# Rework of the second layer's segment-sum: one window loop per edge group on VectorE and TensorE, with shared one-hot buffers and running-count semaphores

A Trainium2 kernel in raw Bass, reviewed for correctness before it was run.

## The reference

~~~python
import numpy as np
import jax
import jax.numpy as jnp
def _softmax(x, axis=-1):
    return jax.nn.softmax(x, axis=axis)
def _gelu(x):
    return jax.nn.gelu(x, approximate=True)
def _silu(x):
    return jax.nn.silu(x)
def _sigmoid(x):
    return jax.nn.sigmoid(x)
def _layernorm(x, axis=-1, eps=1e-05):
    m = jnp.mean(x, axis=axis, keepdims=True)
    v = jnp.var(x, axis=axis, keepdims=True)
    return (x - m) / jnp.sqrt(v + eps)
def _scatter_add(tgt, idx, src, axis=0):
    return tgt.at[idx].add(src)
def _segment_sum(src, seg, n):
    return jax.ops.segment_sum(src, seg, n)
kernel_name = 'mk_gnn_preln_d2_gnn_r8_bb2b6b'
def setup_inputs(seed: int=0):
    np.random.seed(seed)
    _w = jnp.asarray
    def _rec_inputs():
        import jax
        import jax.numpy as jnp
        _gk = jax.random.key(seed)
        x = -0.0003713 + 1 * jax.random.normal(jax.random.fold_in(_gk, 1), (6250, 128), jnp.float32)
        src = jax.random.randint(jax.random.fold_in(_gk, 2), (200000,), 0, 6250, jnp.int32)
        dst = jnp.minimum((6250 * jax.random.uniform(jax.random.fold_in(_gk, 3), (200000,)) ** 2.0).astype(jnp.int32), 49999)
        _o = jnp.argsort(dst, stable=True)
        src = src[_o]
        dst = dst[_o]
        edge_attr_64 = -7.08334e-05 + 0.999895 * jax.random.normal(jax.random.fold_in(_gk, 11), (200000, 64), jnp.float32)
        return (x, src, dst, edge_attr_64)
    x, src, dst, edge_attr_64 = _rec_inputs()
    def _L0_gnn_setup():
        import jax, jax.numpy as jnp
        import numpy as np
        N_NODES = 12500
        def gcn_conv(x, edge_index, W, b):
            n = x.shape[0]
            h = x @ W
            loops = jnp.arange(n, dtype=edge_index.dtype)
            src = jnp.concatenate([edge_index[0], loops])
            dst = jnp.concatenate([edge_index[1], loops])
            ones = jnp.ones(src.shape[0], dtype=h.dtype)
            deg = jax.ops.segment_sum(ones, dst, num_segments=n)
            dinv = jnp.where(deg > 0, jax.lax.rsqrt(deg), 0.0)
            norm = dinv[src] * dinv[dst]
            msg = h[src] * norm[:, None]
            out = jax.ops.segment_sum(msg, dst, num_segments=n)
            return out + b
        key = jax.random.key(seed)
        k1, k2, k3, k4, k5, k6 = jax.random.split(key, 6)
        num_feat, hidden, out_dim = (128, 64, 128)
        x = jax.random.normal(k1, (N_NODES, num_feat), dtype=jnp.float32)
        edge_index = jax.random.randint(k2, (2, 400000), 0, N_NODES, dtype=jnp.int32)
        s1 = 1.0 / np.sqrt(num_feat)
        s2 = 1.0 / np.sqrt(hidden)
        W1 = jax.random.uniform(k3, (num_feat, hidden), jnp.float32, -s1, s1)
        b1 = jnp.zeros((hidden,), jnp.float32)
        W2 = jax.random.uniform(k4, (hidden, out_dim), jnp.float32, -s2, s2)
        b2 = jnp.zeros((out_dim,), jnp.float32)
        return {'x': x, 'edge_index': edge_index, 'W1': W1, 'b1': b1, 'W2': W2, 'b2': b2}
    _L0_gnn_all = _L0_gnn_setup()
    _L0_gnn_in = {k: v for k, v in _L0_gnn_all.items() if k in ('W1', 'b1', 'W2', 'b2')}
    del _L0_gnn_all
    def _L1_gnn_setup():
        import jax, jax.numpy as jnp
        import numpy as np
        N_NODES = 6250
        N_EDGES = 75000
        HIDDEN = 128
        N_RBF = 64
        key = jax.random.key(seed)
        ks = jax.random.split(key, 12)
        s = 1.0 / np.sqrt(HIDDEN)
        sr = 1.0 / np.sqrt(N_RBF)
        return {'h': jax.random.normal(ks[0], (N_NODES, HIDDEN), dtype=jnp.float32), 'rbf': jax.random.normal(ks[1], (N_EDGES, N_RBF), dtype=jnp.float32), 'edge_index': jax.random.randint(ks[2], (2, N_EDGES), 0, N_NODES, dtype=jnp.int64), 'We1': jax.random.uniform(ks[3], (N_RBF, HIDDEN), jnp.float32, -sr, sr), 'be1': jax.random.uniform(ks[4], (HIDDEN,), jnp.float32, -sr, sr), 'We2': jax.random.uniform(ks[5], (HIDDEN, HIDDEN), jnp.float32, -s, s), 'be2': jax.random.uniform(ks[6], (HIDDEN,), jnp.float32, -s, s), 'Wlin': jax.random.uniform(ks[7], (HIDDEN, HIDDEN), jnp.float32, -s, s), 'Wn1': jax.random.uniform(ks[8], (HIDDEN, HIDDEN), jnp.float32, -s, s), 'bn1': jax.random.uniform(ks[9], (HIDDEN,), jnp.float32, -s, s), 'Wn2': jax.random.uniform(ks[10], (HIDDEN, HIDDEN), jnp.float32, -s, s), 'bn2': jax.random.uniform(ks[11], (HIDDEN,), jnp.float32, -s, s)}
    _L1_gnn_all = _L1_gnn_setup()
    _L1_gnn_in = {k: v for k, v in _L1_gnn_all.items() if k in ('We1', 'be1', 'We2', 'be2', 'Wlin', 'Wn1', 'bn1', 'Wn2', 'bn2')}
    del _L1_gnn_all
    return {'x': x, 'src': src, 'dst': dst, 'edge_attr_64': edge_attr_64, 'L0_gnn_W1': _L0_gnn_in['W1'], 'L0_gnn_b1': _L0_gnn_in['b1'], 'L0_gnn_W2': _L0_gnn_in['W2'], 'L0_gnn_b2': _L0_gnn_in['b2'], 'L1_gnn_We1': _L1_gnn_in['We1'], 'L1_gnn_be1': _L1_gnn_in['be1'], 'L1_gnn_We2': _L1_gnn_in['We2'], 'L1_gnn_be2': _L1_gnn_in['be2'], 'L1_gnn_Wlin': _L1_gnn_in['Wlin'], 'L1_gnn_Wn1': _L1_gnn_in['Wn1'], 'L1_gnn_bn1': _L1_gnn_in['bn1'], 'L1_gnn_Wn2': _L1_gnn_in['Wn2'], 'L1_gnn_bn2': _L1_gnn_in['bn2']}
def reference(x, src, dst, edge_attr_64, L0_gnn_W1, L0_gnn_b1, L0_gnn_W2, L0_gnn_b2, L1_gnn_We1, L1_gnn_be1, L1_gnn_We2, L1_gnn_be2, L1_gnn_Wlin, L1_gnn_Wn1, L1_gnn_bn1, L1_gnn_Wn2, L1_gnn_bn2):
    import jax
    import jax.numpy as jnp
    def _L0_gnn_ref(x, edge_index, W1, b1, W2, b2):
        import jax, jax.numpy as jnp
        import numpy as np
        N_NODES = 12500
        def gcn_conv(x, edge_index, W, b):
            n = x.shape[0]
            h = x @ W
            loops = jnp.arange(n, dtype=edge_index.dtype)
            src = jnp.concatenate([edge_index[0], loops])
            dst = jnp.concatenate([edge_index[1], loops])
            ones = jnp.ones(src.shape[0], dtype=h.dtype)
            deg = jax.ops.segment_sum(ones, dst, num_segments=n)
            dinv = jnp.where(deg > 0, jax.lax.rsqrt(deg), 0.0)
            norm = dinv[src] * dinv[dst]
            msg = h[src] * norm[:, None]
            out = jax.ops.segment_sum(msg, dst, num_segments=n)
            return out + b
        h = gcn_conv(x, edge_index, W1, b1)
        h = jax.nn.relu(h)
        out = gcn_conv(h, edge_index, W2, b2)
        return out
    def _L1_gnn_ref(h, rbf, edge_index, We1, be1, We2, be2, Wlin, Wn1, bn1, Wn2, bn2):
        import jax, jax.numpy as jnp
        import numpy as np
        N_NODES = 6250
        N_EDGES = 75000
        HIDDEN = 128
        N_RBF = 64
        src, dst = (edge_index[0], edge_index[1])
        w = jax.nn.silu(rbf @ We1 + be1) @ We2 + be2
        m = w * (h[src] @ Wlin)
        agg = jax.ops.segment_sum(m, dst, num_segments=h.shape[0])
        out = jax.nn.silu(agg @ Wn1 + bn1) @ Wn2 + bn2
        return h + out
    edge_index = jnp.stack([src, dst])
    h = jnp.maximum(_layernorm(x, axis=-1), 0.0)
    x = x + _L0_gnn_ref(h, edge_index, L0_gnn_W1, L0_gnn_b1, L0_gnn_W2, L0_gnn_b2)
    h = jnp.maximum(_layernorm(x, axis=-1), 0.0)
    x = x + _L1_gnn_ref(h, edge_attr_64, edge_index, L1_gnn_We1, L1_gnn_be1, L1_gnn_We2, L1_gnn_be2, L1_gnn_Wlin, L1_gnn_Wn1, L1_gnn_bn1, L1_gnn_Wn2, L1_gnn_bn2)
    return x
_drawn_inputs = setup_inputs
def setup_inputs(seed=0):
    import zlib
    import numpy as np
    out = dict(_drawn_inputs(seed))
    spreads = {'L0_gnn_b1': (0.0, 0.1), 'L0_gnn_b2': (0.0, 0.1)}
    factors = {'L1_gnn_bn1': 5.571}
    for name, (base, spread) in spreads.items():
        noise = np.random.default_rng([zlib.crc32(name.encode()), seed]).standard_normal(out[name].shape)
        drawn = base * np.exp(spread * noise) if base else spread * noise
        out[name] = jnp.asarray(drawn.astype(out[name].dtype))
    for name, factor in factors.items():
        out[name] = (out[name] * factor).astype(out[name].dtype)
    return out
~~~

## The kernel before

This version passed the check below.

Parts that the change does not touch are left out, as marked.

~~~python
import concourse.bass as bass
from concourse import mybir
from contextlib import ExitStack
fp32 = mybir.dt.float32
bf16 = mybir.dt.bfloat16
int32 = mybir.dt.int32
ALU = mybir.AluOpType
ACT = mybir.ActivationFunctionType
AX = mybir.AxisListType
P = 128
N_NODES, N_EDGES = 6250, 200000
F, HID, RBF = 128, 64, 64
NB = -(-N_NODES // P)
LAST_ROWS = N_NODES - (NB - 1) * P
W = 16
NW = NB * P // W
WB = P // W
WC = W * NB
CB = 7
CHUNKS = NB // CB
RB = 4
BATCHES = NB // RB
T = 2
Q = 4
U = Q * T
GE = P * U
G = -(-N_EDGES // GE)
RING = 4
ITERS = G // RING
HALVES = -(-G // P)
FULL1 = N_EDGES // GE - P
EVEN1 = FULL1 // 16 * 16
TAIL = N_EDGES - (P + FULL1) * GE
G1 = G - P
NC = G * U
UNITS = NC
UCOLS = -(-UNITS // P)
LAST_UNITS = UNITS - (UCOLS - 1) * P
FULL_TAIL = TAIL // P
HEAD = 2 * T
TESTS = 8
EXACT = 256
LOW = P // 2
HIGH = NB * P // LOW
PAD_DST = NB * P - 1
PARTS = 3
TW = PARTS * HID
EPS = 1e-5
# ... lines 49 to 51 left out
def gnn_kernel(nc, x, src, dst, edge_attr, W1, b1, W2, b2, We1, be1, We2, be2, Wlin, Wn1, bn1, Wn2, bn2, out):
    ctx = ExitStack()
    with ctx:
        def sb(name, shape, dt):
            return ctx.enter_context(nc.sbuf_tensor(name, shape, dt))
        def sem(name):
            return ctx.enter_context(nc.semaphore(name))
        gcn_table = [nc.dram_tensor(f"gcn_table{i}", (NB * P, TW), bf16, kind="Internal").ap() for i in range(2)]
        adjacency = nc.dram_tensor("adjacency", (NB, P, WB * WC), bf16, kind="Internal").ap()
        lin_table = nc.dram_tensor("lin_table", (NB * P, F), fp32, kind="Internal").ap()
# ... lines 62 to 90 left out
        ACOLS = NB * P + P
# ... lines 92 to 98 left out
        ADJ = 2 * WB * WC
        shared1 = sb("shared1", [P, 2 * ADJ // 4], fp32)
        shared2 = sb("shared2", [P, 2 * ADJ // 4], fp32)
        S3 = 3 * NC + 16
        shared3 = sb("shared3", [P, S3], fp32)
        def part(mem, at, n, dt=fp32):
            v = mem[:, at:at + n]
            return v if dt is fp32 else v.bitcast(dt)
        def halves(v):
            return v.rearrange("p (k e) -> p k e", k=HALVES)
        RAW = HALVES * GE
        raw_d = halves(part(shared1, 0, RAW, int32))
        raw_s = halves(part(shared1, RAW, RAW, int32))
        raw_f = halves(part(shared1, 2 * RAW, RAW))
        dst_i = part(shared1, RAW, NC, int32)
        tmp_i = part(shared1, 0, NC, int32)
        pre = agg
        HOT = TESTS * NW // 2 + WC + P
        adj = [part(m, i * ADJ // 4, ADJ // 4, bf16) for m in (shared1, shared2) for i in range(2)]
        sq = part(shared3, 0, RB * F).rearrange("p (b f) -> p b f", f=F)
        hch_in = part(shared3, RB * F, RB * HID).rearrange("p (b c) -> p b c", b=RB)
        bt = [part(shared3, RB * (F + HID + i * P), RB * P).rearrange("p (b q) -> p b q", q=P) for i in range(2)]
        dlo = part(shared2, CB * F, NC // 2, bf16)
        dhi = part(shared2, CB * F + NC // 2, NC // 2, bf16)
        idx_all = sb("idx_all", [P, NC], int32)
        dst_f = sb("dst_f", [P, NC], fp32)
        KC = NC + 4
        keys = [part(shared3, 0, KC), part(shared3, S3 - KC, KC)]
        src_lo = part(shared3, KC, KC // 2, bf16)
        um_i = sb("um_i", [P, 2, HALVES * U], int32)
        um_f = sb("um_f", [P, 2, HALVES * U], fp32)
# ... lines 130 to 142 left out
        LATE = CHUNKS - 2
# ... lines 144 to 149 left out
        most = sb("most", [P, 1], fp32)
        over_f = sb("over_f", [1, 1], fp32)
        over_i = sb("over_i", [1, 1], int32)
        bounds = sb("bounds", [1, 2 * HALVES * P], int32)
        idx = sb("idx", [P, RING, U], int32)
        gat_w = part(shared2, 0, RING * U * F)
        gat = gat_w.rearrange("p (s u f) -> p s u f", s=RING, u=U)
        gat_b = gat_w.bitcast(bf16).rearrange("p (s c) -> p s c", s=RING)
        ea = part(shared2, RING * U * F, RING * U * RBF).rearrange("p (s c) -> p s c", s=RING)
        HIST_AT = ((pre, HOT), (shared2, CB * F + NC + (CHUNKS - LATE) * CB * F))
        hist_lo = [part(m, at + i * LOW * U // 2, LOW * U // 2, bf16).rearrange("p (q d t) -> p q d t", q=Q, t=T)
                   for m, at in HIST_AT for i in range(2)]
        hist_hi = [part(m, at + LOW * U + i * HIGH * U // 2, HIGH * U // 2, bf16).rearrange("p (q d t) -> p q d t", q=Q, t=T)
                   for m, at in HIST_AT for i in range(2)]
        hot_b = part(shared3, 0, P * U // 2, bf16).rearrange("p (d u) -> p d u", u=U)
        dl_b = sb("dl_b", [P, U], bf16)
        dl_f = sb("dl_f", [P, U], fp32)
        hot_f = [part(m, at, U * P).rearrange("p (u d) -> p u d", u=U)
                 for m, at in ((shared3, 0), (shared1, 8 * F), (shared1, 8 * F + U * P))]
        ea_t = part(shared3, U * P, 4 * P)
        act_t = part(shared3, U * P + 4 * P, 8 * P).rearrange("p (h e) -> p h e", h=2)
        msgs = [part(m, at, 8 * F).rearrange("p (h i f) -> p h i f", h=2, i=4)
                for m, at in ((shared3, U * P + 12 * P), (shared1, 0))]
        c0 = sb("c0", [P, CB, F], fp32)
        c1 = sb("c1", [P, CB, F], fp32)
        hch = sb("hch", [P, CB, F], fp32)
        hid = [c0, hch]
        HC = T * WC // 2
        LO = P * T // 2
        head_words = [m[:, :, :].rearrange("p b f -> p (b f)")[:, 0:HC] for m in (c0, hch)] + \
                     [part(shared2, i * HC, HC) for i in range(2)]
        head_col = [[head_words[2 * i + j].bitcast(bf16).rearrange("p (t c) -> p t c", t=T) for j in range(2)] for i in range(2)]
        loop_words = [sb("loop0", [P, HC + LO], fp32)[:, :], part(shared2, 2 * HC, HC + LO)]
        loop_col = [v[:, 0:HC].bitcast(bf16).rearrange("p (t c) -> p t c", t=T) for v in loop_words]
        loop_lo = [v[:, HC:HC + LO].bitcast(bf16).rearrange("p (d t) -> p d t", t=T) for v in loop_words]
        base_row = loop_words[0][0:1, 0:HALVES * P]
        ones_row = loop_words[0][0:1, HALVES * P:HALVES * P + P]
# ... lines 187 to 189 left out
        CHT = 3 * NC - CB * P
        assert CHT >= max(2 * NC, U * P + 12 * P + 8 * F)
        cht = part(shared3, CHT, CB * P).rearrange("p (b q) -> p b q", q=P)
        st = sb("st", [P, 4, CB], fp32)
        pa = ctx.enter_context(nc.psum_tensor("pa", [P, 2, 512], fp32))
        pb = ctx.enter_context(nc.psum_tensor("pb", [P, 2, 512], fp32))
        pc = ctx.enter_context(nc.psum_tensor("pc", [P, 512], fp32))
        pd = ctx.enter_context(nc.psum_tensor("pd", [P, 512], fp32))
        pe_iota = ctx.enter_context(nc.psum_tensor("pe_iota", [P, 512], fp32))
        pf = ctx.enter_context(nc.psum_tensor("pf", [P, 512], fp32))
# ... lines 200 to 210 left out
        mlp_out = [pc, pd]
        lin_sums = [pc[:, 0:P], pf[:, 0:P]]
        base_ps = pf[:, 0:HALVES * P]
        row_ps = pc[0:1, :]
# ... lines 215 to 266 left out
        tm_ready = sem("tm_ready")
        hi_ready = sem("hi_ready")
        rest_ready = sem("rest_ready")
        mid_ready = sem("mid_ready")
        split_ready = [sem(f"split_ready{i}") for i in range(2)]
        table_stored = [sem(f"table_stored{i}") for i in range(2)]
        out_stored = sem("out_stored")
        rows_free = sem("rows_free")
        class Pass:
            def __init__(self, n):
                self.idx_ready = sem(f"{n}_idx_ready")
                self.gathered = [sem(f"{n}_gathered{s}") for s in range(RING)]
                self.rows_used = sem(f"{n}_rows_used")
                self.hot = sem(f"{n}_hot")
                self.summed = sem(f"{n}_summed")
                self.added = sem(f"{n}_added")
        gcn = [Pass("gcn0"), Pass("gcn1")]
        lin = Pass("lin")
        more_hot = sem("more_hot")
        more_summed = sem("more_summed")
        more_added = sem("more_added")
        base_in = sem("base_in")
        base_out = sem("base_out")
        ea_loaded = [sem(f"ea_loaded{s}") for s in range(RING)]
        ea_clean = sem("ea_clean")
        ea_turned = sem("ea_turned")
        ea_out = sem("ea_out")
        hid_mm = sem("hid_mm")
        hid_act = sem("hid_act")
        w_mm = sem("w_mm")
        msg_ready = sem("msg_ready")
        passed = sem("passed")
        shared_free = sem("shared_free")
        N_W = 17
        N_POOL = 13
        block = ctx.enter_context(nc.Block())
        TABLE_HALVES = [slice(0, (NB + 1) // 2), slice((NB + 1) // 2, NB)]
        def part_of(i):
            return slice(i * HID, (i + 1) * HID)
        def window_spans(eng, regs, b):
            eng.load(regs, windows[0:1, bass.ds(b, 1), :, :].rearrange("a b m w -> a (b m w)"))
        def odd_pair(eng, lead, start, first, end):
            eng.reg_alu(lead, end, first, ALU.subtract)
            eng.reg_add(lead, lead, 1)
            eng.reg_alu(lead, lead, T, ALU.bitwise_and)
            eng.reg_add(start, first, lead)
        def bank_rows(n, k, q):
            return row_banks[n][2 * k + q // 4][0:1, (q % 4) * P:(q % 4) * P + (G1 if k else P)]
        def group_span(eng, regs, g):
            eng.load(regs, bounds[0:1, bass.ds(g * 2, 2)])
        def group_blocks(eng, regs, g):
            group_span(eng, regs, g)
            eng.reg_alu(regs[0], regs[0], 7, ALU.arith_shift_right)
            eng.reg_add(regs[1], regs[1], P - 1)
            eng.reg_alu(regs[1], regs[1], 7, ALU.arith_shift_right)
            return eng.snap(regs[0], min_val=0, max_val=NB - 1), eng.snap(regs[1], min_val=1, max_val=NB)
        @block.sync
        def _(sp):
# ... lines 325 to 335 left out
            def row(v, n):
                return v.rearrange("(a n) -> a n", a=1).to_broadcast([n, v.shape[0]])
            loads = [(w1_sb[:, :], W1), (w2_sb[:, :], W2), (we1_sb[0:RBF, :], We1), (we1_sb[RBF:2 * RBF, :], We1),
                     (we2_sb[:, :], We2), (wlin_sb[:, :], Wlin), (wn1_sb[:, :], Wn1), (wn2_sb[:, :], Wn2),
# ... lines 340 to 346 left out
            def store_adj(b, i):
                sp.wait_ge(win_out, (b + 1) * WB + 2)
                sp.dma_start(adjacency[bass.ds(b, 1), :, :].rearrange("a p c -> p (a c)"), adj[i]).then_inc(adj_stored[i], 16)
            store_adj(0, 0)
            with sp.Fori(0, NB // 2) as it:
                store_adj(it * 2 + 1, 1)
                store_adj(it * 2 + 2, 0)
            sp.wait_ge(over_ready, 1)
            over = sp.alloc_register("over_sp")
            sp.load(over, over_i[0:1, 0:1])
            def store_table(i):
# ... lines 358 to 362 left out
            with sp.Else():
                def load_adj(b, i):
                    sp.dma_start(adj[i], adjacency[bass.ds(b, 1), :, :].rearrange("a p c -> p (a c)")).then_inc(adj_loaded[i], 16)
                sp.wait_ge(adj_stored[0], 16 * (NB // 2 + 1) + 1)
                sp.wait_ge(adj_stored[1], 16 * (NB // 2) + 1)
# ... lines 368 to 406 left out
        def _(pool):
# ... lines 408 to 426 left out
            def gather(ps, table, dest, s):
                for j in range(U):
                    pool.indirect_dma_start(
                        out=dest(s, j), out_offset=None, in_=table,
                        in_offset=bass.IndirectOffsetOnAxis(ap=idx[:, s, j:j + 1], axis=0)).then_inc(ps.gathered[s], 16)
            def edge_pass(ps, table, dest, used, per):
                for s in range(RING):
# ... lines 434 to 450 left out
            with pool.Fori(0, BATCHES) as k:
                pool.wait_ge(ln2.out, k + 1)
                pool.sem_inc(passed, 1)
                pool.dma_start(rows[:, bass.ds(k * RB, RB), :], c1[:, 0:RB, :]).then_inc(ln2.stored, 16)
                pool.wait_ge(ln2.stored, k * 16 + 16)
                pool.sem_inc(rows_free, 1)
# ... lines 457 to 461 left out
        def _(act):
# ... lines 463 to 512 left out
            def next_idx(ps, g, s):
                act.activation(idx[:, s, :], idx_all[:, bass.ds(g * U, U)], ACT.Copy).then_inc(ps.idx_ready, 1)
            def first_idx(ps):
                for s in range(RING):
# ... lines 517 to 529 left out
            def build_block(b, i, k, stored, first=False):
                if not first:
                    act.wait_ge(adj_stored[i], stored + 1)
                for w in range(WB):
                    n = b * WB + w
                    act.wait_ge(head_used[1], n + 3)
                    act.activation(adj[i][:, w * WC:(w + 1) * WC].rearrange("p (h c) -> p h c", h=2),
                                   win_ps[w % 2][:, :, 0:WC // 2], ACT.Copy,
                                   accum_out=counts[:, bass.ds(n, 1)]).then_inc(win_out, 1)
                    if w == 1 and not first:
                        act.wait_ge(key_used[1 - i], k + 1)
# ... lines 541 to 634 left out
        def _(dve):
# ... lines 636 to 662 left out
            step(dve.tensor_copy(mm_f[:, :], mm_i[:, :]))
            dve.tensor_scalar(mm_f[:, HALVES:2 * HALVES], mm_f[:, HALVES:2 * HALVES], 1.0, None, ALU.add).then_inc(mm_ready, 1)
            dve.wait_ge(row_ready, 1)
            dve.tensor_copy(bounds[:, :].rearrange("a (g m) -> a m g", m=2), row_ps.rearrange("a (m g) -> a m g", m=2)).then_inc(bounds_ready, 1)
# ... lines 667 to 686 left out
            step(dve.memset(src_lo[:, NC:KC], 0.0))
            dve.scalar_tensor_tensor(keys[0][:, 0:NC], dst_f[:, :], float(NB), tmp_i, ALU.mult, ALU.add).then_inc(shared_free, 1)
            dve.sem_inc(key_ready[0], 1)
            dve.wait_ge(shared_free, 1)
# ... lines 691 to 715 left out
            for n in range(2):
# ... lines 717 to 719 left out
                if n == 0:
                    dve.tensor_scalar(to, of, float(UNITS - HEAD), None, ALU.min).then_inc(windows_ready, 1)
                else:
                    dve.tensor_scalar(to, of, -float(HEAD), 0.0, ALU.add, ALU.max).then_inc(windows_ready, 1)
            dve.wait_ge(w_loaded, 16 * (N_W - 3))
            dve.wait_ge(pool_consts, N_POOL)
# ... lines 726 to 765 left out
            def gcn_pass(ps):
                dve.reg_mov(pairs, 0)
                dve.sem_inc(ps.added, 1)
                with dve.Fori(0, G) as g:
                    first, end = group_blocks(dve, span, g)
                    with dve.Fori(first, end) as b:
                        step(dve.tensor_scalar(dl_b[:, :], dst_f[:, bass.ds(g * U, U)], neg_base[:, bass.ds(b, 1)], None, ALU.add))
                        dve.tensor_tensor(hot_b, iota_u[:, :, :],
                                          dl_b[:, :].rearrange("p (a u) -> p a u", a=1).to_broadcast([P, P, U]),
                                          ALU.is_equal).then_inc(ps.hot, 1)
                        dve.reg_add(pairs, pairs, 1)
                        dve.wait_ge(ps.summed, pairs)
                        a = agg_gcn[:, bass.ds(b, 1), :].rearrange("p a c -> p (a c)")
                        dve.tensor_tensor(a, a, pc[:, 0:TW], ALU.add).then_inc(ps.added, 1)
                    dve.sem_inc(ps.rows_used, 1)
                dve.reg_add(pairs, pairs, 1)
                dve.wait_ge(ps.added, pairs)
                dve.sem_inc(passed, 1)
            units = [dve.alloc_register(f"units_dve{i}") for i in range(2)]
# ... lines 785 to 841 left out
            build_block(0, 0, 0, first=True)
            with nc.Fori(0, NB // 2, engines=bass.OrderedEngineSet([dve.engine]), hint_back_edge=True) as it:
                build_block(it * 2 + 1, 1, it)
                build_block(it * 2 + 2, 0, it + 1)
# ... lines 846 to 849 left out
            step(dve.tensor_reduce(over_f[:, :], pa[0:1, 0, 0:P], AX.X, ALU.max))
            dve.tensor_scalar(over_i[:, :], over_f[:, :], float(EXACT), None, ALU.is_ge).then_inc(over_ready, 1)
            dve.wait_ge(over_ready, 1)
            over = dve.alloc_register("over_dve")
            dve.load(over, over_i[0:1, 0:1])
            dve.wait_ge(sums_out[0], NB + 2)
# ... lines 856 to 860 left out
            def gcn_sum(first, n, to):
                blocks = bass.ds(first, n)
                a = agg_gcn[:, blocks, :]
                tm = tmsg[:, blocks, :]
                s0 = c0[:, 0:n, 0:HID]
                step(dve.tensor_tensor(s0, a[:, :, 0:HID], a[:, :, HID:2 * HID], ALU.add))
                step(dve.tensor_tensor(s0, s0, a[:, :, 2 * HID:3 * HID], ALU.add))
                step(dve.tensor_tensor(s0, s0, tm, ALU.add))
                return dve.tensor_tensor(to, s0, bc(dinv[:, blocks], HID), ALU.mult)
            def all_rows(ap, n):
                return ap.rearrange("p (a c) -> p a c", a=1).to_broadcast([P, n, ap.shape[1]])
            for blocks in TABLE_HALVES:
                n = blocks.stop - blocks.start
                tm, a = tmsg[:, blocks, :], agg_gcn[:, blocks, :]
                total = a[:, :, part_of(0)]
                step(dve.tensor_tensor(total, total, a[:, :, part_of(1)], ALU.add))
                step(dve.tensor_tensor(total, total, a[:, :, part_of(2)], ALU.add))
                step(dve.tensor_tensor(total, total, tm, ALU.add))
                step(dve.tensor_tensor(total, total, bc(dinv[:, blocks], HID), ALU.mult))
                step(dve.tensor_tensor(total, total, all_rows(b1_all[:, :], n), ALU.add))
                dve.scalar_tensor_tensor(tm, total, 0.0, bc(dinv[:, blocks], HID), ALU.max, ALU.mult).then_inc(tm_ready, 1)
            dve.wait_ge(tm_ready, 4)
# ... lines 883 to 889 left out
            def batch(k, n):
                rows = xr[:, bass.ds(k * RB, n), :]
                dve.wait_ge(sums_out[1], k * RB + (n + 2))
                dve.sem_inc(passed, 1)
                gcn_sum(k * RB, n, hch_in[:, 0:n, :]).then_inc(lin2.h, 1)
                step(dve.tensor_tensor(rows, rows, all_rows(b2_all[:, :], n), ALU.add))
                dve.wait_ge(lin2.mm, k + 1)
                step(dve.tensor_tensor(rows, rows, pb[:, 0, 0:n * F].rearrange("p (b q) -> p b q", q=F), ALU.add))
                dve.sem_inc(lin2.out, 1)
                x0, h = c0[:, 0:n, :], hch[:, 0:n, :]
                step(dve.tensor_reduce(st[:, 0, 0:n], rows, AX.X, ALU.add))
                step(dve.tensor_scalar(st[:, 0, 0:n], st[:, 0, 0:n], -1.0 / F, None, ALU.mult))
                step(dve.tensor_tensor(x0, rows, bc(st[:, 0, 0:n], F), ALU.add))
                step(dve.tensor_tensor(sq[:, 0:n, :], x0, x0, ALU.mult))
                dve.tensor_reduce(st[:, 1, 0:n], sq[:, 0:n, :], AX.X, ALU.add).then_inc(ln2.var, 1)
                dve.wait_ge(ln2.std, k + 1)
                step(dve.reciprocal(st[:, 3, 0:n], st[:, 2, 0:n]))
                dve.scalar_tensor_tensor(h, x0, 0.0, bc(st[:, 3, 0:n], F), ALU.max, ALU.mult).then_inc(ln2.h, 1)
                dve.wait_ge(ln2.h, k + 1)
                step(dve.tensor_tensor(rows, rows, h, ALU.add))
                step(dve.tensor_tensor(rows, rows, all_rows(bn2_all[:, :], n), ALU.add))
            step(dve.memset(ones_row, 1.0))
            dve.tensor_copy(base_row, bounds[:, :].rearrange("a (g m) -> a m g", m=2)[:, 0, :]).then_inc(base_in, 1)
            with dve.Fori(0, BATCHES) as k:
                batch(k, RB)
            batch(BATCHES, 1)
            step(dve.memset(agg_t, 0.0))
            dve.sem_inc(passed, 1)
            step(dve.tensor_copy(iota_ps, iota_f[:, :]))
            dve.sem_inc(lin.added, 2)
            dve.sem_inc(more_added, 1)
            of_group = dst_f[:, :].rearrange("p (g u) -> p g u", u=U)
            dve.wait_ge(base_out, 1)
            step(dve.tensor_tensor(of_group, of_group, bc(base_ps[:, 0:G], U), ALU.subtract))
            dve.sem_inc(passed, 1)
            def messages(g, turns, s):
                rows = gat[:, s, :, :].rearrange("p (i h) f -> p h i f", h=2)
                dve.wait_ge(lin.gathered[s], turns * (16 * U))
                dve.sem_inc(passed, 1)
                for h in range(2):
                    dve.wait_ge(w_mm, g * 2 + (h + 1))
                    dve.tensor_tensor(msgs[s % 2][:, h, :, :], pb[:, h, :].rearrange("p (i f) -> p i f", f=F),
                                      rows[:, h, :, :], ALU.mult).then_inc(msg_ready, 1)
            def compare(to, offsets):
                return dve.tensor_tensor(to[:, :, :], iota_ps.rearrange("p (a d) -> p a d", a=1).to_broadcast([P, U, P]),
                                         bc(offsets, P), ALU.is_equal)
            def one_hots(g, s):
                compare(hot_f[s % 2], dst_f[:, bass.ds(g * U, U)]).then_inc(lin.hot, 1)
            def add_sums(first, s):
                a = agg_t[:, bass.ds(first, P)]
                return dve.tensor_tensor(a, a, lin_sums[s % 2], ALU.add)
            second, nth = dve.alloc_register("second_dve"), dve.alloc_register("nth_dve")
            more, more_next = dve.alloc_register("more_dve"), dve.alloc_register("more_next_dve")
            dve.reg_mov(more, 0)
            def group_sums(g, s):
                first = dve.snap(span[0], min_val=0, max_val=NB * P - 1)
                dve.wait_ge(lin.added, g + 2)
                dve.sem_inc(passed, 1)
                dve.wait_ge(lin.summed, g + 1)
                add_sums(first, s).then_inc(lin.added, 1)
                dve.reg_add(second, span[0], P)
                with dve.If_lt(second, span[1]):
                    dve.wait_ge(lin.added, g + 3)
                    dve.sem_inc(passed, 1)
                    dve.reg_mov(nth, 0)
                    with dve.Fori(dve.snap(second, min_val=P, max_val=NB * P - 1),
                                  dve.snap(span[1], min_val=1, max_val=NB * P), P) as d:
                        dve.reg_add(nth, nth, 1)
                        dve.reg_add(more, more, 1)
                        dve.reg_add(more_next, more, 1)
                        step(dve.tensor_scalar(dl_f[:, :], dst_f[:, bass.ds(g * U, U)],
                                               neg_base[:, bass.ds(dve.snap(nth, min_val=0, max_val=NB), 1)], None, ALU.add))
                        compare(hot_f[2], dl_f[:, :]).then_inc(more_hot, 1)
                        dve.wait_ge(more_summed, more)
                        add_sums(d, s).then_inc(more_added, 1)
                        dve.wait_ge(more_added, more_next)
                        dve.sem_inc(passed, 1)
                    dve.sem_inc(passed, 1)
            messages(0, 1, 0)
            one_hots(0, 0)
            with dve.Fori(0, ITERS - 1) as it:
                for s in range(1, RING + 1):
                    g = it * RING + s
                    group_span(dve, span, g - 1)
                    messages(g, it + (s // RING + 1), s % RING)
                    one_hots(g, s)
                    group_sums(g - 1, s - 1)
            for s in range(1, RING):
                g = (ITERS - 1) * RING + s
                group_span(dve, span, g - 1)
                messages(g, ITERS, s)
                one_hots(g, s)
                group_sums(g - 1, s - 1)
            group_span(dve, span, G - 1)
            group_sums(G - 1, RING - 1)
            for k in range(BATCHES + 1):
# ... lines 986 to 988 left out
                dve.tensor_tensor(rows, rows, mlp_out[k % 2][:, 0:n * F].rearrange("p (b q) -> p b q", q=F),
                                  ALU.add).then_inc(down.out, 1)
        @block.tensor
        def _(pe):
# ... lines 993 to 1045 left out
            HIST = ITERS // CHUNKS
            assert HIST * CHUNKS == ITERS
            wide = iota_t[:, :, :].rearrange("p d t -> p (d t)")[:, 0:P * T].rearrange("p (a c) -> p a c", a=1).to_broadcast([P, 2, P * T])
            def histogram(first, n):
                with pe.Fori(0, n) as i:
                    for s in range(RING):
                        pe.wait_ge(hist_hot, (first + i) * (2 * RING) + (2 * s + 2))
# ... lines 1053 to 1090 left out
            def head_counts(ps, n, w, j):
                for t in range(T):
                    pe.wait_ge(head_hot[j], n * T + (t + 1))
                    last = tile_counts(ps, head_lo[w % 2][:, :, j * T + t], head_col[w % 2][j][:, t, :],
                                       first=(j == 0 and t == 0), end=(j == 1 and t == T - 1))
                return last.then_inc(head_used[j], 1)
            def build_block(b, i, first=False):
                window_spans(pe, ranges, b)
# ... lines 1099 to 1136 left out
            def gcn_pass(ps):
                pe.reg_mov(pairs, 0)
                with pe.Fori(0, ITERS) as it:
                    for s in range(RING):
# ... lines 1141 to 1143 left out
                        pe.sem_inc(passed, 1)
                        with pe.Fori(first, end) as b:
                            pe.reg_add(pairs, pairs, 1)
                            pe.wait_ge(ps.added, pairs)
                            pe.sem_inc(passed, 1)
                            pe.wait_ge(ps.hot, pairs)
                            for u in range(U):
                                last = pe.matmul(pc[:, 0:TW], hot_b[:, :, u], gat_b[:, s, u * TW:(u + 1) * TW],
                                                 start=(u == 0), stop=(u == U - 1))
                            last.then_inc(ps.summed, 1)
            def batch_turn(nd, i, k, n, rows, to):
                pe.wait_ge(nd.h, k + 1)
# ... lines 1156 to 1175 left out
            with pe.If_ne(over, 0):
                gcn_pass(gcn[0])
                gcn_pass(gcn[1])
                with pe.Fori(0, BATCHES) as k:
                    batch_steps(k, RB)
            with pe.Else():
                pe.wait_ge(split_ready[1], 2)
                def convolve_batch(i, last_batch=True, one_before=True):
                    for j in range(RB):
                        pe.wait_ge(adj_loaded[j], i * 16 + 16)
                        convolve(1, i * RB + j, adj[j], sums[j % 2])
                        if j == 0 and one_before:
                            norm_product(i - 2, RB)
                        if j == 0 and last_batch:
                            sums_turn(i - 1, RB)
                        if j == 1 and last_batch:
                            sums_product(i - 1, RB)
                        if j == 3 and last_batch:
                            norm_turn(i - 1, RB)
                convolve_batch(0, last_batch=False, one_before=False)
                convolve_batch(1, one_before=False)
                with pe.Fori(2, BATCHES) as i:
                    convolve_batch(i)
                pe.wait_ge(adj_loaded[0], (BATCHES + 1) * 16)
# ... lines 1200 to 1208 left out
                last.then_inc(ea_turned, 1)
            def layer1(g):
                pe.wait_ge(ea_out, g + 1)
                for h in range(2):
                    half = slice(h * RBF, (h + 1) * RBF)
                    pe.matmul(pa[:, h, :], we1_sb[half, :], ea_t[half, :], start=True, stop=True).then_inc(hid_mm, 1)
            def layer2(g):
                for h in range(2):
                    if not isinstance(g, int) or g > 0:
                        pe.wait_ge(msg_ready, g * 2 + (h - 1))
                        pe.sem_inc(passed, 1)
                    pe.matmul(pb[:, h, :], ones3[:, :], be2_parts[:, :, :].rearrange("p i f -> p (i f)"),
                              start=True, stop=False)
                    pe.wait_ge(hid_act, g * 2 + (h + 1))
                    for i in range(4):
                        last = pe.matmul(pb[:, h, i * F:(i + 1) * F], act_t[:, h, i * P:(i + 1) * P], we2_sb[:, :],
                                         start=False, stop=(i == 3))
                    last.then_inc(w_mm, 1)
            second = pe.alloc_register("second_pe")
            more, more_next = pe.alloc_register("more_pe"), pe.alloc_register("more_next_pe")
            def window_sums(hot, s):
                for h in range(2):
                    for i in range(4):
                        last = pe.matmul(lin_sums[s % 2], msgs[s % 2][:, h, i, :], hot[:, 2 * i + h, :],
                                         start=(h == 0 and i == 0), stop=(h == 1 and i == 3))
                return last
            def group_sums(g, s):
                group_span(pe, span, g)
                pe.wait_ge(msg_ready, g * 2 + 2)
                pe.sem_inc(passed, 1)
                pe.wait_ge(lin.added, g + 1)
                pe.sem_inc(passed, 1)
                pe.wait_ge(lin.hot, g + 1)
                window_sums(hot_f[s % 2], s).then_inc(lin.summed, 1)
                pe.reg_add(second, span[0], P)
                with pe.If_lt(second, span[1]):
                    with pe.Fori(second, span[1], P):
                        pe.reg_add(more, more, 1)
                        pe.reg_add(more_next, more, 1)
                        pe.wait_ge(more_hot, more)
                        window_sums(hot_f[2], s).then_inc(more_summed, 1)
                        pe.wait_ge(more_added, more_next)
                        pe.sem_inc(passed, 1)
                    pe.sem_inc(passed, 1)
            pe.wait_ge(base_in, 1)
            pe.matmul(base_ps, ones_row, base_row, start=True, stop=True).then_inc(base_out, 1)
            pe.reg_mov(more, 0)
            turn_ea(0, 1, 0)
            layer1(0)
            turn_ea(1, 1, 1)
            layer2(0)
            layer1(1)
            turn_ea(2, 1, 2)
            with pe.Fori(0, ITERS - 1) as it:
                for s in range(1, RING + 1):
                    g = it * RING + s
                    layer2(g)
                    layer1(g + 1)
                    turn_ea(g + 2, it + ((s + 2) // RING + 1), (s + 2) % RING)
                    group_sums(g - 1, s - 1)
            for s in range(1, RING):
                g = (ITERS - 1) * RING + s
                layer2(g)
                if g + 1 < G:
                    layer1(g + 1)
                if g + 2 < G:
                    turn_ea(g + 2, ITERS + (1 if g + 2 == G - 1 else 0), (g + 2) % RING)
                group_sums(g - 1, s - 1)
            group_sums(G - 1, RING - 1)
            def mlp_up(k, n):
                if k > 1:
                    pe.wait_ge(up.out, k - 1)
                pe.matmul(pb[:, k % 2, 0:n * P], wn1_sb[:, :], agg_t[:, k * RB * P:(k * RB + n) * P],
                          start=True, stop=True).then_inc(up.mm, 1)
            def mlp_down(k, n):
                pe.wait_ge(up.out, k + 1)
                if k > 1:
                    pe.wait_ge(down.out, k - 1)
                for j in range(n):
                    last = pe.matmul(mlp_out[k % 2][:, j * F:(j + 1) * F], hid[k % 2][:, j, :], wn2_sb[:, :],
                                     start=True, stop=True)
                last.then_inc(down.mm, 1)
            blocks_of = [RB] * BATCHES + [1]
            pe.wait_ge(lin.added, G + 2)
            pe.sem_inc(passed, 1)
            mlp_up(0, blocks_of[0])
            for k, n in enumerate(blocks_of):
                if k + 1 <= BATCHES:
                    mlp_up(k + 1, blocks_of[k + 1])
                mlp_down(k, n)
_INS = ['x', 'src', 'dst', 'edge_attr_64', 'L0_gnn_W1', 'L0_gnn_b1', 'L0_gnn_W2', 'L0_gnn_b2', 'L1_gnn_We1', 'L1_gnn_be1',
        'L1_gnn_We2', 'L1_gnn_be2', 'L1_gnn_Wlin', 'L1_gnn_Wn1', 'L1_gnn_bn1', 'L1_gnn_Wn2', 'L1_gnn_bn2']
def kernel(**inputs):
    import numpy as _np
    import concourse.bacc as _bacc
    from concourse import mybir as _mybir
    from concourse.bass_utils import run_bass_kernel_spmd as _run
    nc = _bacc.Bacc("TRN2", target_bir_lowering=False, num_devices=1)
    arrays, args = {}, []
    for name in _INS:
        a = _np.ascontiguousarray(inputs[name])
        arrays[f"in_{name}_dram"] = a
        args.append(nc.dram_tensor(f"in_{name}_dram", a.shape, _mybir.dt.from_np(a.dtype), kind="ExternalInput").ap())
    args.append(nc.dram_tensor("out_dram", (N_NODES, F), _mybir.dt.float32, kind="ExternalOutput").ap())
    gnn_kernel(nc, *args)
    r = _run(nc, [arrays], core_ids=[0])
    return r.results[0]["out_dram"]
~~~

## The change

The last message-passing stage sums each group of 1024 sorted edges into windows of 128 nodes with one-hot matmuls. The first window and any further windows used to be separate paths, with a third one-hot buffer and three extra semaphores. The new version runs one loop over all windows of a group on both engines and counts trips in `pairs`. VectorE builds the next window's one-hot in the group's own buffer after each sum, so one `next_hot` semaphore replaces the `more_*` set.

~~~diff
--- before.py
+++ after.py
@@ -164,9 +164,9 @@
         hot_b = part(shared3, 0, P * U // 2, bf16).rearrange("p (d u) -> p d u", u=U)
         dl_b = sb("dl_b", [P, U], bf16)
         dl_f = sb("dl_f", [P, U], fp32)
         hot_f = [part(m, at, U * P).rearrange("p (u d) -> p u d", u=U)
-                 for m, at in ((shared3, 0), (shared1, 8 * F), (shared1, 8 * F + U * P))]
+                 for m, at in ((shared3, 0), (shared1, 8 * F))]
         ea_t = part(shared3, U * P, 4 * P)
         act_t = part(shared3, U * P + 4 * P, 8 * P).rearrange("p (h e) -> p h e", h=2)
         msgs = [part(m, at, 8 * F).rearrange("p (h i f) -> p h i f", h=2, i=4)
                 for m, at in ((shared3, U * P + 12 * P), (shared1, 0))]
@@ -281,11 +281,9 @@
                 self.summed = sem(f"{n}_summed")
                 self.added = sem(f"{n}_added")
         gcn = [Pass("gcn0"), Pass("gcn1")]
         lin = Pass("lin")
-        more_hot = sem("more_hot")
-        more_summed = sem("more_summed")
-        more_added = sem("more_added")
+        next_hot = sem("next_hot")
         base_in = sem("base_in")
         base_out = sem("base_out")
         ea_loaded = [sem(f"ea_loaded{s}") for s in range(RING)]
         ea_clean = sem("ea_clean")
@@ -915,10 +913,10 @@
             batch(BATCHES, 1)
             step(dve.memset(agg_t, 0.0))
             dve.sem_inc(passed, 1)
             step(dve.tensor_copy(iota_ps, iota_f[:, :]))
-            dve.sem_inc(lin.added, 2)
-            dve.sem_inc(more_added, 1)
+            dve.sem_inc(lin.added, 1)
+            dve.sem_inc(next_hot, 1)
             of_group = dst_f[:, :].rearrange("p (g u) -> p g u", u=U)
             dve.wait_ge(base_out, 1)
             step(dve.tensor_tensor(of_group, of_group, bc(base_ps[:, 0:G], U), ALU.subtract))
             dve.sem_inc(passed, 1)
@@ -937,35 +935,23 @@
                 compare(hot_f[s % 2], dst_f[:, bass.ds(g * U, U)]).then_inc(lin.hot, 1)
             def add_sums(first, s):
                 a = agg_t[:, bass.ds(first, P)]
                 return dve.tensor_tensor(a, a, lin_sums[s % 2], ALU.add)
-            second, nth = dve.alloc_register("second_dve"), dve.alloc_register("nth_dve")
-            more, more_next = dve.alloc_register("more_dve"), dve.alloc_register("more_next_dve")
-            dve.reg_mov(more, 0)
+            nth = dve.alloc_register("nth_dve")
+            dve.reg_mov(pairs, 0)
             def group_sums(g, s):
-                first = dve.snap(span[0], min_val=0, max_val=NB * P - 1)
-                dve.wait_ge(lin.added, g + 2)
-                dve.sem_inc(passed, 1)
-                dve.wait_ge(lin.summed, g + 1)
-                add_sums(first, s).then_inc(lin.added, 1)
-                dve.reg_add(second, span[0], P)
-                with dve.If_lt(second, span[1]):
-                    dve.wait_ge(lin.added, g + 3)
+                dve.reg_mov(nth, 0)
+                with dve.Fori(dve.snap(span[0], min_val=0, max_val=NB * P - 1),
+                              dve.snap(span[1], min_val=1, max_val=NB * P), P) as d:
+                    dve.reg_add(nth, nth, 1)
+                    dve.reg_add(pairs, pairs, 1)
+                    dve.wait_ge(lin.added, pairs)
                     dve.sem_inc(passed, 1)
-                    dve.reg_mov(nth, 0)
-                    with dve.Fori(dve.snap(second, min_val=P, max_val=NB * P - 1),
-                                  dve.snap(span[1], min_val=1, max_val=NB * P), P) as d:
-                        dve.reg_add(nth, nth, 1)
-                        dve.reg_add(more, more, 1)
-                        dve.reg_add(more_next, more, 1)
-                        step(dve.tensor_scalar(dl_f[:, :], dst_f[:, bass.ds(g * U, U)],
-                                               neg_base[:, bass.ds(dve.snap(nth, min_val=0, max_val=NB), 1)], None, ALU.add))
-                        compare(hot_f[2], dl_f[:, :]).then_inc(more_hot, 1)
-                        dve.wait_ge(more_summed, more)
-                        add_sums(d, s).then_inc(more_added, 1)
-                        dve.wait_ge(more_added, more_next)
-                        dve.sem_inc(passed, 1)
-                    dve.sem_inc(passed, 1)
+                    dve.wait_ge(lin.summed, pairs)
+                    add_sums(d, s).then_inc(lin.added, 1)
+                    step(dve.tensor_scalar(dl_f[:, :], dst_f[:, bass.ds(g * U, U)],
+                                           neg_base[:, bass.ds(dve.snap(nth, min_val=0, max_val=NB), 1)], None, ALU.add))
+                    compare(hot_f[s % 2], dl_f[:, :]).then_inc(next_hot, 1)
             messages(0, 1, 0)
             one_hots(0, 0)
             with dve.Fori(0, ITERS - 1) as it:
                 for s in range(1, RING + 1):
@@ -1223,37 +1209,27 @@
                     for i in range(4):
                         last = pe.matmul(pb[:, h, i * F:(i + 1) * F], act_t[:, h, i * P:(i + 1) * P], we2_sb[:, :],
                                          start=False, stop=(i == 3))
                     last.then_inc(w_mm, 1)
-            second = pe.alloc_register("second_pe")
-            more, more_next = pe.alloc_register("more_pe"), pe.alloc_register("more_next_pe")
-            def window_sums(hot, s):
-                for h in range(2):
-                    for i in range(4):
-                        last = pe.matmul(lin_sums[s % 2], msgs[s % 2][:, h, i, :], hot[:, 2 * i + h, :],
-                                         start=(h == 0 and i == 0), stop=(h == 1 and i == 3))
-                return last
             def group_sums(g, s):
                 group_span(pe, span, g)
                 pe.wait_ge(msg_ready, g * 2 + 2)
                 pe.sem_inc(passed, 1)
-                pe.wait_ge(lin.added, g + 1)
+                pe.wait_ge(lin.hot, g + 1)
                 pe.sem_inc(passed, 1)
-                pe.wait_ge(lin.hot, g + 1)
-                window_sums(hot_f[s % 2], s).then_inc(lin.summed, 1)
-                pe.reg_add(second, span[0], P)
-                with pe.If_lt(second, span[1]):
-                    with pe.Fori(second, span[1], P):
-                        pe.reg_add(more, more, 1)
-                        pe.reg_add(more_next, more, 1)
-                        pe.wait_ge(more_hot, more)
-                        window_sums(hot_f[2], s).then_inc(more_summed, 1)
-                        pe.wait_ge(more_added, more_next)
-                        pe.sem_inc(passed, 1)
+                with pe.Fori(span[0], span[1], P):
+                    pe.reg_add(pairs, pairs, 1)
+                    pe.wait_ge(lin.added, pairs)
                     pe.sem_inc(passed, 1)
+                    pe.wait_ge(next_hot, pairs)
+                    for h in range(2):
+                        for i in range(4):
+                            last = pe.matmul(lin_sums[s % 2], msgs[s % 2][:, h, i, :], hot_f[s % 2][:, 2 * i + h, :],
+                                             start=(h == 0 and i == 0), stop=(h == 1 and i == 3))
+                    last.then_inc(lin.summed, 1)
             pe.wait_ge(base_in, 1)
             pe.matmul(base_ps, ones_row, base_row, start=True, stop=True).then_inc(base_out, 1)
-            pe.reg_mov(more, 0)
+            pe.reg_mov(pairs, 0)
             turn_ea(0, 1, 0)
             layer1(0)
             turn_ea(1, 1, 1)
             layer2(0)
@@ -1288,9 +1264,10 @@
                     last = pe.matmul(mlp_out[k % 2][:, j * F:(j + 1) * F], hid[k % 2][:, j, :], wn2_sb[:, :],
                                      start=True, stop=True)
                 last.then_inc(down.mm, 1)
             blocks_of = [RB] * BATCHES + [1]
-            pe.wait_ge(lin.added, G + 2)
+            pe.reg_add(pairs, pairs, 1)
+            pe.wait_ge(lin.added, pairs)
             pe.sem_inc(passed, 1)
             mlp_up(0, blocks_of[0])
             for k, n in enumerate(blocks_of):
                 if k + 1 <= BATCHES:
~~~

## The check

The check is the build for the chip, then a run in the instruction-level simulator with its race detector on. The run must end, and the outputs must be finite and agree with the reference within bounds. The ways it can end:

A. it passes
B. a data race: two accesses to the same memory (SBUF, PSUM or DRAM) that nothing orders, a PSUM bank conflict among them
C. a semaphore race: a wait that different increments can meet, or an increment or clear that is not ordered with a wait and can change what the wait sees
D. deadlock or hang: instructions wait on each other for ever, whether the build finds the cycle, the simulator stops, or the run times out
E. NaN or inf turns up in an output or on the way
F. wrong values: finite, but they differ from the reference by more than the check allows
G. a read of memory that was never written or still holds another tile's data, or an access out of bounds
H. the build refuses the kernel: no space, an operand or instruction that the hardware rules do not allow, or a check of the builder such as low-precision accumulation
I. the chip stops the program with an error

## The review, before the run

**Trip counts.** `dst` is sorted and follows 6250·u². The sparsest full group covers about 64 nodes (1024 edges at about 16 per node). The last group runs from about 6230 to the pad node 6271. So `Fori(span[0], span[1], P)` runs once per group, and the total is G = 196 trips. Both engines read the same `bounds`, so their trip counts agree even with more windows.

**`lin.added`.** It starts at 1 and gains one per trip. Trip n waits for n on both engines, which is the initial count plus n−1 adds. The closing `pe.reg_add(pairs, pairs, 1)` waits for 197, exactly the final value, so `agg_t` is complete before `mlp_up`. No visible line still waits for the old `G + 2`.

**`next_hot`.** It starts at 1 and gains one per trip. TensorE trip n needs n. Increment n+1 is issued only after `dve.wait_ge(lin.summed, pairs)` for trip n, so no other increment can meet the wait.

**`lin.summed` and `lin.hot`.** `lin.summed` gains one per trip and is waited for with the same `pairs`. `lin.hot` still counts groups. `one_hots(g+1)` may already be issued while TensorE waits for g+1. The old kernel also relied on VectorE's in-order increments there.

**Deadlock.** TensorE runs `layer2(g+1)` before `group_sums(g)`. VectorE runs `messages(g+1)`, `one_hots(g+1)`, then `group_sums(g)`. The speculative one-hot of group g−1 needs only `lin.summed` for g−1, which TensorE posts before `layer2(g+1)`. No cycle appears. TensorE loses its one-group run-ahead, which costs only time.

**`hot_f`, TensorE reads.** VectorE overwrites `hot_f[s % 2]` only after `lin.summed` for that trip, so the matmuls have finished reading. `one_hots(g)` has already filled the other parity. `one_hots(g+1)` comes later in VectorE order and replaces the unused one-hot, so the final values are right.

**`hot_f`, VectorE over VectorE.** This place deserves the least trust. The last compare of group g−1 and `one_hots(g+1)` write the same buffer.
- Between them the only waits are those of `messages(g+1)` on `lin.gathered` and `w_mm`.
- `w_mm` for g+1 comes from `layer2(g+1)`, which TensorE runs before it waits for that `next_hot`. No semaphore therefore orders the two writes.
- They are two writes by one strict-FIFO engine, with no read between them. The Trainium skill's VectorE page reports stale same-engine read-after-write, and says the vendor's back end skips the semaphore only on ordered same-engine edges. A write-after-write fits that exemption.
- A detector that demands a semaphore for every same-engine overlap would report it.

**`dl_f`.** `step(...)` orders its write before the compare. The next write follows `lin.summed`, which TensorE posts only after `next_hot` covers that compare. This holds across groups too.

**`agg_t`.** Each add waits for the previous one through `lin.added`. The start is at most 6271, so the window ends at 6399, inside `ACOLS` = 6400.

**`msgs`.** `messages(g)` rewrites the parity last read for g−2, after every sum of g−2 was awaited.

**PSUM.** `lin_sums` alternates between `pc` and `pf`. TensorE now waits for the previous add before each sum. `base_ps` in `pf` is read before any `lin.hot` increment, which TensorE awaits. By the bank count `iota_ps` should be alone in `pe_iota`, so the extra compare meets no writer.

**Tail.** The last speculative compare writes `shared1` and is awaited by nobody. The visible tail uses `c0`, `hch`, `agg_t`, `pb`, `pc` and `pd`, so nothing collides.

**Build and numerics.** `neg_base` is indexed at 1 on the real data, inside the range the previous version already built. `pairs` and `span` are registers that the GCN pass already uses. The `passed` carriers keep two waits from meeting. The discarded one-hot is finite and the arithmetic is unchanged.

Chances: A 0.61, B 0.26, C 0.03, D 0.04, E 0.01, F 0.02, G 0.01, H 0.02, I 0.00.

Forecast: A

## The result

The version failed with a data race.

~~~text
RaceCondition: Single-core race (core 0)
WRITE(shared3) without proper synchronization with prior op WRITE(shared3) which is DVE instruction #3578, but this WRITE is only synchronized with DVE instructions through #3577.
Prior Instruction I-6680 : DVE TensorTensor wait:S[dve_done]>=R[DVE_dve_steps] out=[dt.float32@shared3_set:[[4720, 128], [1, 1024]]] in=[dt.float32@pe_iota_set:[[512, 128], [0, 8], [1, 128]], dt.float32@dl_f_set:[[8, 128], [1, 8], [0, 128]]] op=AluOpType.is_equal  update:S[next_hot]++1
Current Instruction I-6702 : DVE TensorTensor out=[dt.float32@shared3_set:[[4720, 128], [1, 1024]]] in=[dt.float32@pe_iota_set:[[512, 128], [0, 8], [1, 128]], dt.float32@dst_f_set:R[DVE_tmp_6707][[1568, 128], [1, 8], [0, 128]]] op=AluOpType.is_equal  update:S[lin_hot]++1
  Fil
~~~

## The repair

A later version passed the same check. Against the failing version:

~~~diff
--- before.py
+++ after.py
@@ -925,31 +925,36 @@
                 dve.wait_ge(lin.gathered[s], turns * (16 * U))
                 dve.sem_inc(passed, 1)
                 for h in range(2):
                     dve.wait_ge(w_mm, g * 2 + (h + 1))
                     dve.tensor_tensor(msgs[s % 2][:, h, :, :], pb[:, h, :].rearrange("p (i f) -> p i f", f=F),
                                       rows[:, h, :, :], ALU.mult).then_inc(msg_ready, 1)
             def compare(to, offsets):
                 return dve.tensor_tensor(to[:, :, :], iota_ps.rearrange("p (a d) -> p a d", a=1).to_broadcast([P, U, P]),
                                          bc(offsets, P), ALU.is_equal)
+            hots = dve.alloc_register("hots_dve")
+            dve.reg_mov(hots, 1)
             def one_hots(g, s):
+                dve.wait_ge(next_hot, hots)
+                dve.sem_inc(passed, 1)
                 compare(hot_f[s % 2], dst_f[:, bass.ds(g * U, U)]).then_inc(lin.hot, 1)
             def add_sums(first, s):
                 a = agg_t[:, bass.ds(first, P)]
                 return dve.tensor_tensor(a, a, lin_sums[s % 2], ALU.add)
             nth = dve.alloc_register("nth_dve")
             dve.reg_mov(pairs, 0)
             def group_sums(g, s):
                 dve.reg_mov(nth, 0)
                 with dve.Fori(dve.snap(span[0], min_val=0, max_val=NB * P - 1),
                               dve.snap(span[1], min_val=1, max_val=NB * P), P) as d:
                     dve.reg_add(nth, nth, 1)
                     dve.reg_add(pairs, pairs, 1)
+                    dve.reg_add(hots, hots, 1)
                     dve.wait_ge(lin.added, pairs)
                     dve.sem_inc(passed, 1)
                     dve.wait_ge(lin.summed, pairs)
                     add_sums(d, s).then_inc(lin.added, 1)
                     step(dve.tensor_scalar(dl_f[:, :], dst_f[:, bass.ds(g * U, U)],
                                            neg_base[:, bass.ds(dve.snap(nth, min_val=0, max_val=NB), 1)], None, ALU.add))
                     compare(hot_f[s % 2], dl_f[:, :]).then_inc(next_hot, 1)
             messages(0, 1, 0)
             one_hots(0, 0)
~~~

## Which parts matter

Each of these was run through the same check:

- only the part of the repair at lines 934 to 935 (from `def one_hots(g, s):`) of the failing version: failed with a data race, as before

## Why

**The two writes.** `group_sums` now ends every trip with `compare(hot_f[s % 2], dl_f[:, :]).then_inc(next_hot, 1)`. `one_hots` writes the same buffer with `compare(hot_f[s % 2], dst_f[:, bass.ds(g * U, U)]).then_inc(lin.hot, 1)`. The message names this pair: the prior write reads `dl_f` and updates `next_hot`, and the current one reads `dst_f` and updates `lin_hot`. Both cover 1024 words per partition from the start of `shared3`. With row length S3 = 3·1568 + 16 = 4720 and P·U = 1024, that is `hot_f[0]`.

**Order on VectorE.** Loop step s = 1 issues `messages(1)`, `one_hots(1)`, `group_sums(0)`. The last compare of `group_sums(0)` writes `hot_f[0]`. Step s = 2 issues `messages(2)`, then `one_hots(2)`, which writes `hot_f[0]` again. This is the first such pair in code order and fits the message, which prints no trip.

**What VectorE waits for in between.** Only `lin.gathered` and `w_mm` lie between the two writes.
- `w_mm` for group 2 comes from `layer2(2)`, and TensorE runs that before `group_sums(1)`.
- TensorE's trip for `group_sums(0)` waits for `next_hot` ≥ 1, which the initial `sem_inc` already meets.
- With one window per group, as the inputs give, the compare in question brings `next_hot` to 2. The first wait for 2 is in `group_sums(1)`, after `layer2(2)`.
- So no wait seen by VectorE carries that compare's completion.

The prior compare itself waits on `dve_done`, through `step` on the `tensor_scalar` before it. That fits "only synchronized with DVE instructions through #3577", one short of #3578.

**Why the old form was ordered.** `one_hots` had `hot_f[0]` and `hot_f[1]` to itself, and TensorE summed each one-hot before VectorE passed `dve.wait_ge(lin.summed, g + 1)`. Further windows used `hot_f[2]`, guarded by `more_hot` and `more_summed`. In the new form every compare but the last of a group is still consumed that way. The last has no consumer before `one_hots` overwrites it.

**The repair.** `hots` starts at 1 and gains one per trip. `next_hot` starts at 1 and gains one per trip's compare. At `one_hots(g+1)`, after all trips through group g−1, `dve.wait_ge(next_hot, hots)` asks for exactly the value that the last compare brings. It waits only for earlier VectorE work, so it adds no cycle. For `one_hots(0)` and `one_hots(1)` no such compare has been issued; the initial increment alone meets the wait, which passes at once.

The run of the part at lines 934 to 935 is decisive about the count. It has the register, the wait and the `passed` increment, but not `dve.reg_add(hots, hots, 1)`. `hots` then stays at 1, the wait is always met, and the race remained. The wait and its advancing count are needed together. The repair supplies the missing order; it does not hide the pair from the detector.

`dve.sem_inc(passed, 1)` follows what the kernel does after many of its waits. Whether the repair needs it is not run. The repair leaves `lin.added`, `lin.summed`, `dl_f` and the TensorE side as they were, and the race does not come from them.

Not settled: the output of the failing version, since the detector stopped the run, and the exact pair reported in the run of the part, whose message is not printed.

## On a chip

Harm on a chip is not shown, and probably only the checker objects. The Trainium skill's pages describe VectorE's queue as strict FIFO and measure stale data between two VectorE instructions only for a read that directly follows a write, a hazard that one intervening VectorE instruction removed; here two multiplies lie between two writes. The skill reports no measurement of two such writes, and if the earlier one did land last, TensorE would sum with the wrong one-hot.

## The review in hindsight

The review found the exact pair, showed that `w_mm` does not cover it, and wrote "No semaphore therefore orders the two writes." It then chose A, with 0.26 on B.

The step that went wrong is "A write-after-write fits that exemption." The exemption it cited is how the vendor's compiler back end treats ordered same-engine edges. It was taken, unchecked, as the rule of the simulator's race detector, which is what the check runs.

The code argued the other way. In the code around this change, VectorE's own dependences are closed by explicit waits: `step(...)`, and `dve.wait_ge(lin.added, pairs)` before each add. In the version before, each rewrite of a `hot_f` buffer came after a wait on the sums that had consumed it. The new last compare was the one `hot_f` write with neither a `step` nor a consumer that VectorE awaited before the overwrite.

The review's last remark on the point, that a detector asking for a semaphore on every same-engine overlap "would report it", was the correct forecast. The counts of `lin.added`, `next_hot` and `lin.summed` were sound, and the repair builds on them.

## What to carry to other kernels

When a loop is changed to prepare the next trip's data at the end of each trip, follow the last trip: its result may have no consumer, and then no consumer's semaphore orders it before the buffer's next writer. In this hand-synchronised code the race detector reported two overlapping VectorE writes with no wait between them that carried the first one's completion, even though nothing read the buffer in between. A wait added for this must advance with the writes: with its count frozen at the initial value, the run raced as before.
